# Graph network with GRU and layer norm: add of each edge group split from its matmuls, looser ordering for finishing blocks, one more one-hot buffer

A Trainium2 kernel in raw Bass, reviewed for correctness before it was run.

## The reference

~~~python
import numpy as np
import jax
import jax.numpy as jnp
def _softmax(x, axis=-1):
    return jax.nn.softmax(x, axis=axis)
def _gelu(x):
    return jax.nn.gelu(x, approximate=True)
def _silu(x):
    return jax.nn.silu(x)
def _sigmoid(x):
    return jax.nn.sigmoid(x)
def _layernorm(x, axis=-1, eps=1e-05):
    m = jnp.mean(x, axis=axis, keepdims=True)
    v = jnp.var(x, axis=axis, keepdims=True)
    return (x - m) / jnp.sqrt(v + eps)
def _scatter_add(tgt, idx, src, axis=0):
    return tgt.at[idx].add(src)
def _segment_sum(src, seg, n):
    return jax.ops.segment_sum(src, seg, n)
kernel_name = 'mk_gnn_resnorm_d1_gnn_r8_4d5555'
def setup_inputs(seed: int=0):
    np.random.seed(seed)
    _w = jnp.asarray
    def _rec_inputs():
        import jax
        import jax.numpy as jnp
        _gk = jax.random.key(seed)
        x = -0.000202 + 1 * jax.random.normal(jax.random.fold_in(_gk, 1), (12500, 128), jnp.float32)
        src = jax.random.randint(jax.random.fold_in(_gk, 2), (200000,), 0, 12500, jnp.int32)
        dst = jnp.minimum((12500 * jax.random.uniform(jax.random.fold_in(_gk, 3), (200000,)) ** 2.0).astype(jnp.int32), 99999)
        _o = jnp.argsort(dst, stable=True)
        src = src[_o]
        dst = dst[_o]
        edge_type_9 = jax.random.randint(jax.random.fold_in(_gk, 12), (200000,), 0, 9, jnp.int32)
        return (x, src, dst, edge_type_9)
    x, src, dst, edge_type_9 = _rec_inputs()
    def _L0_gnn_setup():
        import jax, jax.numpy as jnp
        import numpy as np
        NUM_EDGE_TYPES = 8
        HIDDEN = 128
        N_NODES = 6250
        N_EDGES = 75000
        def _gru_cell(x, h, W_ih, W_hh, b_ih, b_hh):
            H = h.shape[-1]
            gi = x @ W_ih.T + b_ih
            gh = h @ W_hh.T + b_hh
            i_r, i_z, i_n = (gi[:, :H], gi[:, H:2 * H], gi[:, 2 * H:])
            h_r, h_z, h_n = (gh[:, :H], gh[:, H:2 * H], gh[:, 2 * H:])
            r = jax.nn.sigmoid(i_r + h_r)
            z = jax.nn.sigmoid(i_z + h_z)
            n = jnp.tanh(i_n + r * h_n)
            return (1.0 - z) * n + z * h
        key = jax.random.key(seed)
        ks = jax.random.split(key, 10)
        H = HIDDEN
        h = jax.random.normal(ks[0], (N_NODES, H), dtype=jnp.float32)
        edge_index = jax.random.randint(ks[1], (2, N_EDGES), 0, N_NODES, dtype=jnp.int32)
        edge_type = jax.random.randint(ks[2], (N_EDGES,), 0, NUM_EDGE_TYPES + 1, dtype=jnp.int32)
        s = 1.0 / np.sqrt(H)
        W_msg = jax.random.uniform(ks[3], (H, H), jnp.float32, -s, s)
        b_msg = jax.random.uniform(ks[4], (H,), jnp.float32, -s, s)
        edge_embed = jax.random.normal(ks[5], (NUM_EDGE_TYPES + 1, H), dtype=jnp.float32)
        W_ih = jax.random.uniform(ks[6], (3 * H, H), jnp.float32, -s, s)
        W_hh = jax.random.uniform(ks[7], (3 * H, H), jnp.float32, -s, s)
        b_ih = jax.random.uniform(ks[8], (3 * H,), jnp.float32, -s, s)
        b_hh = jax.random.uniform(ks[9], (3 * H,), jnp.float32, -s, s)
        return {'h': h, 'edge_index': edge_index, 'edge_type': edge_type, 'num_nodes': N_NODES, 'W_msg': W_msg, 'b_msg': b_msg, 'edge_embed': edge_embed, 'W_ih': W_ih, 'W_hh': W_hh, 'b_ih': b_ih, 'b_hh': b_hh}
    _L0_gnn_all = _L0_gnn_setup()
    _L0_gnn_in = {k: v for k, v in _L0_gnn_all.items() if k in ('W_msg', 'b_msg', 'edge_embed', 'W_ih', 'W_hh', 'b_ih', 'b_hh')}
    del _L0_gnn_all
    return {'x': x, 'src': src, 'dst': dst, 'edge_type_9': edge_type_9, 'L0_gnn_W_msg': _L0_gnn_in['W_msg'], 'L0_gnn_b_msg': _L0_gnn_in['b_msg'], 'L0_gnn_edge_embed': _L0_gnn_in['edge_embed'], 'L0_gnn_W_ih': _L0_gnn_in['W_ih'], 'L0_gnn_W_hh': _L0_gnn_in['W_hh'], 'L0_gnn_b_ih': _L0_gnn_in['b_ih'], 'L0_gnn_b_hh': _L0_gnn_in['b_hh']}
def reference(x, src, dst, edge_type_9, L0_gnn_W_msg, L0_gnn_b_msg, L0_gnn_edge_embed, L0_gnn_W_ih, L0_gnn_W_hh, L0_gnn_b_ih, L0_gnn_b_hh):
    import jax
    import jax.numpy as jnp
    def _L0_gnn_ref(h, edge_index, edge_type, num_nodes, W_msg, b_msg, edge_embed, W_ih, W_hh, b_ih, b_hh):
        import jax, jax.numpy as jnp
        import numpy as np
        NUM_EDGE_TYPES = 8
        HIDDEN = 128
        N_NODES = 6250
        N_EDGES = 75000
        def _gru_cell(x, h, W_ih, W_hh, b_ih, b_hh):
            H = h.shape[-1]
            gi = x @ W_ih.T + b_ih
            gh = h @ W_hh.T + b_hh
            i_r, i_z, i_n = (gi[:, :H], gi[:, H:2 * H], gi[:, 2 * H:])
            h_r, h_z, h_n = (gh[:, :H], gh[:, H:2 * H], gh[:, 2 * H:])
            r = jax.nn.sigmoid(i_r + h_r)
            z = jax.nn.sigmoid(i_z + h_z)
            n = jnp.tanh(i_n + r * h_n)
            return (1.0 - z) * n + z * h
        src = edge_index[0]
        dst = edge_index[1]
        src_h = h[src] @ W_msg.T + b_msg
        emb = edge_embed[jnp.clip(edge_type, 0, NUM_EDGE_TYPES)]
        msg = src_h + emb
        messages = jax.ops.segment_sum(msg, dst, num_segments=num_nodes)
        h_new = _gru_cell(messages, h[:num_nodes], W_ih, W_hh, b_ih, b_hh)
        result = jnp.zeros_like(h).at[:num_nodes].set(h_new)
        return result
    edge_index = jnp.stack([src, dst])
    x = _layernorm(x + _L0_gnn_ref(x, edge_index, edge_type_9, 12500, L0_gnn_W_msg, L0_gnn_b_msg, L0_gnn_edge_embed, L0_gnn_W_ih, L0_gnn_W_hh, L0_gnn_b_ih, L0_gnn_b_hh), axis=-1)
    return x
_drawn_inputs = setup_inputs
def setup_inputs(seed=0):
    import zlib
    import numpy as np
    out = dict(_drawn_inputs(seed))
    spreads = {}
    factors = {'L0_gnn_b_ih': 5.821, 'L0_gnn_b_hh': 7.52}
    for name, (base, spread) in spreads.items():
        noise = np.random.default_rng([zlib.crc32(name.encode()), seed]).standard_normal(out[name].shape)
        drawn = base * np.exp(spread * noise) if base else spread * noise
        out[name] = jnp.asarray(drawn.astype(out[name].dtype))
    for name, factor in factors.items():
        out[name] = (out[name] * factor).astype(out[name].dtype)
    return out
~~~

## The kernel before

This version passed the check below.

Parts that the change does not touch are left out, as marked.

~~~python
import math
import concourse.bass as bass
from concourse import mybir
from contextlib import ExitStack
N, H, E, NT = 12500, 128, 200000, 9
P = 128
G = 4
TILES = 1564
T0 = 476
NG = TILES - T0
GROUPS = NG // G
EP = TILES * P
W = 96
D = 15
NB = 3
DB = D // NB
HI = 98
TAIL = N - (HI - 1) * P
BC = DB * HI
RING = 23
KB = 3
ROUNDS = TILES // RING
GP = 384
DP = 512
BN = 256
LOW0 = 4 * BN
CB0 = 6
DCAP = BN * CB0
R = 13 * BN
NBLK = (N + BN - 1) // BN
ACC = N + 100
DUMP = N
EPS = 1e-5
MARGIN = 130.0
PARTS = 4
XU = 4
UNITS = -(-HI // XU)
PRE = 10
PER = 3
Z0 = 3
SETTLED = 8
LEAD = 5
REST = 8
AHEAD = 3
SWITCH = 18
STEPS = (2, 3)
SHIFT = 3
DW = DCAP + D + 1
XS = 3 * HI * H // 2
# ... lines 50 to 54 left out
ALU = mybir.AluOpType
ACT = mybir.ActivationFunctionType
AX = mybir.AxisListType.X
ET = mybir.EngineType
def place(rank):
    return N * (rank / E) ** 2
def width(g):
    r = min(E, T0 * P + 512 * (g + 1))
    nodes = 512 * 2.0 * N * r / (E * E)
    return min(W, 4 * math.ceil((nodes + 7.0 * math.sqrt(512.0) * nodes / 512 + 4) / 4))
def dense_groups():
    out, t = [], 0
    while t < T0:
        best = 1
        for k in (2, 3, 4, 5, 6, 8, 12, 16):
            r = (t + k) * P
            per_node = E * E / (2.0 * N * r)
            if place(r) - place(t * P) + 5.5 * math.sqrt(P * k) / per_node + 1 <= D - 1:
                best = k
        best = min(best, T0 - t)
        out.append((t, best))
        t += best
    while len(out) % 4:
        i = max(range(len(out)), key=lambda j: out[j][1])
        t, k = out[i]
        out[i:i + 1] = [(t, k - k // 2), (t + k - k // 2, k // 2)]
    return out
DG = dense_groups()
QUADS = len(DG) // 4
def runs():
    out = []
    for j, (t, k) in enumerate(DG):
        if out and out[-1][2] == k:
            out[-1][3] += 1
        else:
            out.append([j, t, k, 1])
    return out
STAGES = ("hh", "ms", "ih", "rz", "t2", "th", "yt", "turn", "bn", "sd", "ln")
SLOTS = (("hh", "ms"), ("ih", "rz"), ("t2", "th", "zero"), ("yt",), ("turn",), ("bn", "sd"), ("ln",))
def dense_units():
    units = []
    for q in range(QUADS + 1):
        for s in range(4):
            if q < QUADS:
                t, k = DG[4 * q + s]
                units += [(0.63, ("B", 4 * q + s, e)) for e in range(t, t + k)]
            if q:
                units.append((1.84, ("F", q - 1, s)))
        if q:
            units.append((0.0, ("A", q - 1)))
    return units
def schedule():
    units = dense_units()
    cost = {"hh": 3.1, "ih": 1.4, "turn": 0.3}
    total = sum(w for w, _ in units) + 4.8 * (NBLK - REST // 3) + 0.5 * (GROUPS - REST - LEAD)
    items, lb, ub, lbd, low, clear, lowd = [], [], [], [], LOW0, LOW0 + Z0 * BN, 0
    first, second, main = list(range(LOW0 // BN)), list(range(LOW0 // BN, CB0)), list(range(CB0, NBLK))
    done, spent, active, late, added = 0, 0.0, [], None, 0
    def pick(g, top):
        if first and (added == QUADS or place(DG[4 * added][0] * P) - MARGIN >= BN * (first[0] + 1)):
            return first.pop(0)
        if late is not None and second:
            return second.pop(0)
        if main and (g >= GROUPS - 1 or top - MARGIN >= BN * (main[0] + 1)):
            return main.pop(0)
        return None
    def step(g, top):
        nonlocal done, low, lowd, clear
        out = []
        for a in list(active):
            slot = a.pop(0)
            for it in slot:
                if it[0] == "zero":
                    clear = max(clear, BN * (it[2] + 1) + R)
            out += slot
            if not a:
                active.remove(a)
        if late is None:
            free = not active
        else:
            free = len(active) < 2 and (not active or len(SLOTS) - len(active[-1]) >= SHIFT - 1)
        b = pick(g, top) if free else None
        if b is not None:
            slots = [[(s, done, b) for s in slot if s != "zero" or b >= CB0] for slot in SLOTS]
            if b >= CB0:
                low = BN * (b + 1)
                if b == CB0:
                    slots[0].insert(0, ("merge",))
                elif (BN * b - LOW0) % R == 0:
                    slots[0].insert(0, ("wrap", b))
            elif b < LOW0 // BN:
                lowd = BN * (b + 1)
            done += 1
            active.append(slots)
        return out
    x = PRE
    for g in range(GROUPS):
        lb.append(float(low))
        ub.append(float(clear - W))
        top = place(min(E, T0 * P + 512 * (g + 1)))
        assert top + MARGIN < clear - W
        chunks = [[("G", g)]]
        for _ in range(PER):
            if x < UNITS + 2:
                chunks.append([("X", x)])
                x += 1
        if Z0 <= g - SETTLED + Z0 < R // BN:
            chunks.append([("clear", g - SETTLED + Z0)])
            clear = LOW0 + BN * (g - SETTLED + Z0 + 1)
        if not units and late is None and low > DCAP:
            late = done
        n = STEPS[late is not None]
        outs = [step(g, top) for _ in range(n)]
        spent += sum(cost.get(it[0], 0.0) for out in outs for it in out) + (0.5 if g >= LEAD else 0.0)
        while units and g >= LEAD and spent <= total * (g - LEAD) / (GROUPS - REST - LEAD):
            w, u = units.pop(0)
            spent += w
            chunks.append([u])
            if u[0] == "A":
                lbd += 4 * [float(lowd)]
                added += 1
        for c in range(n):
            chunks[(len(chunks) * c) // n].extend(outs[c])
        for c in chunks:
            items += c
    assert not units and late is not None and x == UNITS + 2
    while active or first or second or main:
        items += step(GROUPS, N)
    return items, lb, ub, late, lbd
ITEMS, LB, UB, LATE, LBD = schedule()
WG = [width(g) for g in range(GROUPS)]
ORDER = [it[2] for it in ITEMS if it[0] == "hh"]
def updates_before():
    n, out = 0, {}
    for it in ITEMS:
        out[it] = n
        n += {"G": 1, "A": 8, "zero": 1, "clear": 1, "merge": 2, "wrap": 2}.get(it[0], 0)
    return out
BEFORE = updates_before()
def wing(i, slow):
    return 0 if slow or i < LATE else (i - LATE + 1) % 2
def before(i, slow):
    j = i - 1
    while j >= 0 and wing(j, slow) != wing(i, slow):
        j -= 1
    return j + 1
def gnn_kernel(nc, x, xT, srcT, dstT, dstG, dstD, dstE, typT, low, wmT, bmsg, emb, wihT, whhT, bih, bhh, out):
    ctx = ExitStack()
    with ctx:
        def sb(name, shape, dt=F32):
            return ctx.enter_context(nc.sbuf_tensor(name, shape, dt))
        def pb(name, shape):
            return ctx.enter_context(nc.psum_tensor(name, shape, F32))
        def sem(name):
            return ctx.enter_context(nc.semaphore(name))
        mem = sb("mem", [P, XS + 2 * (R + W) + 2 * DW])
        xs = mem[:, 0:XS].bitcast(BF16).rearrange("p (h c f) -> p h c f", c=3, h=HI)
        ring = mem[:, XS:XS + 2 * (R + W)].rearrange("p (a n) -> p a n", a=2)
# ... lines 213 to 220 left out
        typI = bbuf[:, 3100:3100 + TILES].bitcast(I32)
        hiI = bbuf[:, 4664:4664 + T0].bitcast(I32)
        loI = bbuf[:, 4664 + T0:4664 + 2 * T0].bitcast(I32)
        idx = sb("idx", [P, TILES], I32)
        rel = sb("rel", [P, GROUPS, G], F16)
        key = sb("key", [P, T0], F16)
        lo = sb("lo", [P, T0], F16)
        dre = sb("dre", [P, T0], F16)
        typ = sb("typ", [P, TILES], F16)
        gbI = sb("gbI", [1, GROUPS], I32)
        dbI = sb("dbI", [1, len(DG)], I32)
        chk = bbuf[0:1, 0:3 * GROUPS + 3 * len(DG)]
        vi = sb("vi", [1, 8])
        flag = sb("flag", [1, 1], I32)
        dbase = sb("dbase", [P, len(DG)])
        dmax = sb("dmax", [1, len(DG)])
        iota = sb("iota", [P, D * HI], F16)
        iotaF = sb("iotaF", [P, W])
# ... lines 239 to 241 left out
        ohs = sb("ohs", [P, AHEAD, G * W])
        lbF = ohs[0:1, :, :].rearrange("p a w -> p (a w)")[:, 0:3 * GROUPS + len(DG)]
        tohb = sb("tohb", [P, AHEAD, G, NT], BF16)
        ohk = sb("ohk", [P, KB, D * HI], BF16)
        ohl = sb("ohl", [P, KB, P], BF16)
        ohd = sb("ohd", [P, 2, 4, D], BF16)
        tohd = sb("tohd", [P, 2, 4, NT], BF16)
# ... lines 249 to 274 left out
        rs = sb("rs", [P, 2])
        sd = sb("sd", [P, 2])
        x_d = nc.dram_tensor("x_split", (N, 3 * H), BF16, kind="Internal").ap()
        g_d = nc.dram_tensor("g_scratch", (2 * GP,), F32, kind="Internal").ap()
        d_d = nc.dram_tensor("d_scratch", (2 * DP,), F32, kind="Internal").ap()
# ... lines 280 to 289 left out
        names = ("s_idx s_gl s_dl s_dt s_tl s_lb s_w s_io s_id s_d s_mg s_md s_sg s_sd2 s_bg s_bd2 s_fl "
                 "s_used s_oh s_grp s_acc s_ok  s_kd s_bd s_eb s_fd s_toh s_tr s_sl s_main "
                 "s_pm s_ms s_hh s_pg s_rz s_t2 s_n s_y s_pt s_mv s_sd s_ln s_xc s_p1 s_xe s_p2 s_xl s_xw s_nid").split()
        S = {n: sem(n) for n in names}
# ... lines 294 to 304 left out
        def unit(u):
            return u * XU, min((u + 1) * XU, HI)
        def size(b):
            n = min(BN, N - b * BN)
# ... lines 309 to 319 left out
        def _(sp):
            sp.dma_start(gI[:, :, :], dstG).then_inc(S["s_gl"], 16)
            sp.dma_start(dstI, dstT).then_inc(S["s_dt"], 16)
            sp.dma_start(typI, typT).then_inc(S["s_tl"], 16)
            sp.dma_start(lbF, low).then_inc(S["s_lb"], 16)
            def load_x(u):
                if u >= 4:
# ... lines 327 to 372 left out
            for j in range(2):
                sp.wait_ge(s_o[j], 16 * len(ORDER[j::2]))
        @block.gpsimd
        def _(pool):
# ... lines 377 to 404 left out
        def _(v):
# ... lines 406 to 418 left out
            v.tensor_reduce(mm[:, 0, :], gI, AX, ALU.min)
            v.tensor_reduce(mm[:, 1, :], gI, AX, ALU.max).then_inc(S["s_mg"], 1)
            v.wait_ge(S["s_dl"], 16)
            v.tensor_reduce(md[:, 0, :], dI, AX, ALU.min)
            v.tensor_reduce(md[:, 1, :], dI, AX, ALU.max).then_inc(S["s_md"], 1)
            more(v.memset(den[:, :, :], 0.0))
            more(v.memset(ring[:, :, 0:Z0 * BN], 0.0))
# ... lines 426 to 448 left out
            settle()
            c1, c2, c3 = (chk[:, 3 * GROUPS + k * nd:3 * GROUPS + (k + 1) * nd] for k in range(3))
            more(v.tensor_tensor(part(chk, 0, GROUPS), part(chk, 0, GROUPS), part(lbF, 2, GROUPS), ALU.is_ge))
            more(v.tensor_scalar(c1, dmax[:, :], float(DCAP), None, ALU.is_ge))
            more(v.tensor_tensor(c3, part(lbF, 3, nd), dbase[0:1, :], ALU.is_gt))
            link(v.tensor_tensor(c2, dmax[:, :], dbase[0:1, :], ALU.subtract))
            link(v.tensor_scalar(c2, c2, float(D), None, ALU.is_ge))
            link(v.tensor_reduce(vi[:, 0:1], chk, AX, ALU.add))
            v.tensor_copy(flag[:, :], vi[:, 0:1]).then_inc(S["s_fl"], 1)
# ... lines 458 to 461 left out
            for j, t, k, n in runs():
                more(v.tensor_tensor(dre[:, t:t + n * k].rearrange("p (n k) -> p n k", k=k),
                                     dstI[:, NG + t:NG + t + n * k].rearrange("p (n k) -> p n k", k=k),
                                     dbase[:, j:j + n].unsqueeze(2).to_broadcast([P, n, k]), ALU.subtract))
            over = chk[:, 0:GROUPS]
            for _ in range((N - LOW0) // R):
                link(v.tensor_scalar(over, g0, float(LOW0 + R), float(R), ALU.is_ge, ALU.mult))
                link(v.tensor_tensor(g0, g0, over, ALU.subtract))
            more(v.tensor_scalar(gbI[:, :], g0, float(LOW0), None, ALU.subtract))
            more(v.tensor_copy(lo[:, :], loI))
            more(v.scalar_tensor_tensor(out=key[:, :], in0=dre[:, :], scalar=float(HI), in1=hiI,
                                        op0=ALU.mult, op1=ALU.add))
            v.wait_ge(S["s_w"], 16 * 7)
# ... lines 475 to 478 left out
            bad = read_flag(ET.DVE)
            def final(kind, i, b, slow, seen):
                n0, n, q = size(b)
                k = wing(i, slow)
# ... lines 483 to 487 left out
                xx = xb[:, i % 2, 0:n]
                if kind == "t2":
                    v.wait_ge(S["s_rz"], 2 * i + 2)
                    v.wait_ge(S["s_pg"], i + 1)
                    link(v.scalar_tensor_tensor(out=t[:, 0, :], in0=pB[:, 0:n], scalar=bh[:, 2:3],
                                                in1=r[:, 0, :], op0=ALU.add, op1=ALU.mult))
                    v.tensor_tensor(t[:, 1, :], t[:, 0, :], pB[:, BN:BN + n], ALU.add).then_inc(S["s_t2"], 1)
                elif kind == "yt":
                    v.wait_ge(S["s_n"], i + 1)
                    more(v.tensor_tensor(t[:, 0, :], xx, t[:, 2, :], ALU.subtract))
# ... lines 498 to 501 left out
                    v.tensor_tensor(yT[:, 0:n], t[:, 0, :], t[:, 1, :], ALU.add).then_inc(S["s_y"], 1)
                elif kind == "bn":
                    v.wait_ge(S["s_pt"], i + 1)
                    for s in range(2):
# ... lines 506 to 509 left out
                    ins.then_inc(S["s_mv"], 1)
                elif kind == "ln":
                    v.wait_ge(S["s_sd"], i + 1)
                    if i >= 2:
                        v.wait_ge(s_o[i % 2], 16 * (i // 2))
                    link(v.reciprocal(rs[0:q, :], sd[0:q, :]))
                    for s in range(2):
                        ins = v.tensor_scalar(yo[0:q, i % 2, s, :], pC[0:q, BN + s * H:BN + (s + 1) * H],
                                              mv[0:q, s, 0:1], rs[0:q, s:s + 1], ALU.subtract, ALU.mult)
                    ins.then_inc(S["s_ln"], 1)
                    v.wait_ge(S["s_ln"], i + 1)
                elif kind == "zero":
                    v.wait_ge(S["s_pm"], i + 1)
                    v.wait_ge(S["s_acc"], seen)
                    v.memset(ring[:, :, o:o + n], 0.0).then_inc(S["s_acc"], 1)
            linked = cnt[0]
            with v.If(bad == 0):
                settle()
                regs = {}
                def prepare(it):
# ... lines 530 to 540 left out
                    elif it[0] == "B":
                        _, j, e = it
                        b = e % KB
                        if e >= KB:
                            v.wait_ge(S["s_kd"], e - KB + 1)
                        if e % 4 == 0:
                            m = e // 4 % 2
                            v.tensor_tensor(ohd[:, m, :, :], dre[:, e:e + 4].unsqueeze(2).to_broadcast([P, 4, D]),
                                            iota[:, 0:D].unsqueeze(1).to_broadcast([P, 4, D]), ALU.is_equal)
                            v.tensor_tensor(tohd[:, m, :, :],
                                            typ[:, NG + e:NG + e + 4].unsqueeze(2).to_broadcast([P, 4, NT]),
                                            iota[:, 0:NT].unsqueeze(1).to_broadcast([P, 4, NT]), ALU.is_equal)
                        v.tensor_scalar(ohl[:, b, :], iota[:, 0:P], lo[:, e:e + 1], None, ALU.is_equal)
                        v.tensor_scalar(ohk[:, b, :], iota[:, :], key[:, e:e + 1], None,
                                        ALU.is_equal).then_inc(S["s_ok"], 1)
                def load_bases(table, at, k, hi):
                    _, vals = nc.values_load_multi_w_load_instructions(
                        table[0:1, at:at + k], engines=[ET.DVE], min_val=0, max_val=hi,
                        skip_runtime_bounds_check_because="the least destination of a group is a node")
                    return vals
                def consume(it):
                    seen = BEFORE[it]
                    if it[0] == "G":
                        g = it[1]
                        if g % 4 == 0:
                            for j, q in enumerate(load_bases(gbI, g, min(4, GROUPS - g), R - 1)):
                                regs[g + j] = q
                        v.wait_ge(S["s_grp"], g + 1)
                        if seen:
                            v.wait_ge(S["s_acc"], seen)
                        d = ring[:, :, bass.ds(regs[g], WG[g])]
                        v.tensor_tensor(d, d, g2[:, :, 0:WG[g]], ALU.add).then_inc(S["s_acc"], 1)
                    elif it[0] == "clear":
                        if it[1] == Z0:
                            v.wait_ge(S["s_p1"], UNITS)
                        o = it[1] * BN
                        v.memset(ring[:, :, o:o + BN], 0.0).then_inc(S["s_acc"], 1)
                    elif it[0] == "merge":
                        v.wait_ge(S["s_acc"], seen)
                        m = den[:, :, LOW0:DCAP]
                        v.tensor_tensor(m, m, ring[:, :, 0:DCAP - LOW0], ALU.add).then_inc(S["s_acc"], 1)
                        v.wait_ge(S["s_acc"], seen + 1)
                        v.memset(ring[:, :, 0:DCAP - LOW0], 0.0).then_inc(S["s_acc"], 1)
                    elif it[0] == "wrap":
                        v.wait_ge(S["s_acc"], seen)
                        m = ring[:, :, 0:W]
                        v.tensor_tensor(m, m, ring[:, :, R:R + W], ALU.add).then_inc(S["s_acc"], 1)
                        v.wait_ge(S["s_acc"], seen + 1)
                        v.memset(ring[:, :, R:R + W], 0.0).then_inc(S["s_acc"], 1)
                    elif it[0] == "A":
                        q = it[1]
                        bases = load_bases(dbI, 4 * q, 4, DCAP - 1)
                        v.wait_ge(S["s_fd"], q + 1)
                        for s in range(4):
                            v.wait_ge(S["s_acc"], seen + max(0, 2 * s - 1))
                            d = den[:, 0, bass.ds(bases[s], D)]
                            v.tensor_tensor(d, d, psf[:, s * D:(s + 1) * D], ALU.add).then_inc(S["s_acc"], 1)
                            if s:
                                v.wait_ge(S["s_acc"], seen + 2 * s)
                            c = den[0:NT, 1, bass.ds(bases[s], D)]
                            v.tensor_tensor(c, c, cb[:, q % 2, s * D:(s + 1) * D], ALU.add).then_inc(S["s_acc"], 1)
                    elif it[0] in STAGES or it[0] == "zero":
                        final(*it, False, seen)
                ahead = {None: [("G", 0)]}
                for kind, back in (("G", AHEAD - 1), ("B", KB - 1)):
                    own = [it for it in ITEMS if it[0] == kind]
                    for a, it in enumerate(own):
                        if it != ("G", 0):
                            ahead.setdefault(own[a - back] if a >= back else ("G", 0), []).append(it)
                for it in ahead[None]:
                    prepare(it)
                for it in ITEMS:
                    consume(it)
                    for nxt in ahead.get(it, []):
                        prepare(nxt)
            with v.Else():
                cnt[0] = linked
                settle()
                v.wait_ge(S["s_p1"], PRE)
                v.wait_ge(S["s_xe"], PRE - 1)
                v.wait_ge(S["s_xl"], PRE - 2)
                link(v.memset(mem[:, 0:2 * ACC], 0.0))
                v.drain().then_inc(S["s_sl"], 1)
                with v.Fori(0, ROUNDS) as i:
                    for s in range(RING):
                        t = i * RING + s
                        v.wait_ge(S["s_tr"], t + 1)
                        v.tensor_tensor(tohs[:, :], typ[:, bass.ds(t, 1)].to_broadcast([P, NT]),
                                        iotaF[:, 0:NT], ALU.is_equal).then_inc(S["s_toh"], 1)
                        v.wait_ge(S["s_tr"], t + 2)
# ... lines 631 to 640 left out
                for i, b in enumerate(ORDER):
                    for s in STAGES:
                        final(s, i, b, True, 0)
        @block.tensor
        def _(pe):
            def split(t):
                if t < UNITS:
                    h0, h1 = unit(t)
                    m = (h1 - h0) * H
                    pe.wait_ge(s_xd[t % 4], 16 * (t // 4 + 1) + (16 if h1 == HI else 0))
                    if t >= 4:
                        pe.wait_ge(S["s_xl"], t - 3)
                    pe.matmul(xbank[t % 4][:, 0:m], ident[:, :], x1[:, t % 4, 0:m], start=True, stop=True,
                              skip_group_check=True)
                    pe.wait_ge(S["s_xc"], t + 1)
                    pe.matmul(xbank[t % 4][:, 0:m], nid[:, :], xs[:, h0:h1, 0, :], start=False,
                              stop=True, skip_group_check=True).then_inc(S["s_p1"], 1)
                if 1 <= t <= UNITS:
                    h0, h1 = unit(t - 1)
                    m = (h1 - h0) * H
                    pe.wait_ge(S["s_xe"], t)
                    pe.matmul(xbank[(t - 1) % 4][:, 0:m], nid[:, :], xs[:, h0:h1, 1, :], start=False,
                              stop=True, skip_group_check=True).then_inc(S["s_p2"], 1)
            pe.wait_ge(S["s_id"], 2)
# ... lines 665 to 668 left out
            bad = read_flag(ET.PE)
            def final(kind, i, b, slow, seen):
                n0, n, q = size(b)
                xx = xb[:, i % 2, 0:n]
# ... lines 673 to 675 left out
                yT = yTs[w]
                if kind == "hh":
                    if slow:
                        pe.wait_ge(S["s_main"], 1)
                    else:
                        pe.wait_ge(S["s_acc"], seen)
                    o = (n0 - LOW0) % R
                    sums = whole[:, :, n0:n0 + n] if slow else \
                        den[:, :, n0:n0 + n] if b < CB0 else ring[:, :, o:o + n]
                    if p:
                        pe.wait_ge(S["s_ln"], p)
                    if i == 0 and not slow:
                        pe.wait_ge(S["s_xl"], UNITS)
                    if w and p == 0:
                        pe.wait_ge(S["s_eb"], 3 * len(DG))
                    pe.matmul(pC[:, 0:n], wm[:, :], sums[:, 0, :], start=True, stop=False,
                              skip_group_check=True)
                    pe.matmul(pC[:, 0:n], em[:, :], sums[0:NT, 1, :], start=False, stop=True,
                              skip_group_check=True).then_inc(S["s_pm"], 1)
                    pe.wait_ge(s_x[i % 2], 16 * (i // 2 + 1))
# ... lines 696 to 698 left out
                    for k, (bank, o) in enumerate(((pA, 0), (pA, BN), (pB, 0))):
                        pe.matmul(bank[:, o:o + n], whh[:, k * H:(k + 1) * H], xx, start=(o == 0),
                                  stop=(k == 2), skip_group_check=True)
                elif kind == "ih":
                    pe.wait_ge(S["s_ms"], i + 1)
                    for k, (bank, o) in enumerate(((pA, 0), (pA, BN), (pB, BN))):
                        ins = pe.matmul(bank[:, o:o + n], wih[:, k * H:(k + 1) * H], yT[:, 0:n], start=False,
                                        stop=True, skip_group_check=True)
                    ins.then_inc(S["s_pg"], 1)
                elif kind == "turn":
                    pe.wait_ge(S["s_y"], i + 1)
                    yv = yT[:, 0:n].rearrange("f (p s) -> f s p", s=2)
                    for s in range(2):
                        ins = pe.transpose(pC[0:q, BN + s * H:BN + (s + 1) * H], yv[:, s, :], ident[:, :])
                    ins.then_inc(S["s_pt"], 1)
            with pe.If(bad == 0):
                pe.wait_ge(S["s_id"], 2)
                for it in ITEMS:
                    if it[0] == "G":
                        g = it[1]
                        w = WG[g]
                        oh, oh16 = onehots(g)
                        pe.wait_ge(S["s_oh"], g + 1)
                        if g:
                            pe.wait_ge(S["s_acc"], BEFORE[("G", g - 1)] + 1)
                        for j in range(G):
                            p = g * G + j
                            pe.wait_ge(s_g[p % RING], 16 * (p // RING + 1))
                            if g < SWITCH:
                                ins = pe.matmul(g2[:, 0, 0:w], xg32(p % RING), oh[:, j, :], start=(j == 0),
                                                stop=(j == G - 1), skip_group_check=True)
                            else:
                                for c in range(3):
                                    ins = pe.matmul(g2[:, 0, 0:w], xg[:, p % RING, c * H:(c + 1) * H], oh16[:, j, :],
                                                    start=(j == 0 and c == 0), stop=(j == G - 1 and c == 2),
                                                    skip_group_check=True)
                            ins.then_inc(S["s_used"], 1)
                        for j in range(G):
                            ins = pe.matmul(g2[0:NT, 1, 0:w], tohb[:, g % AHEAD, j, :], oh16[:, j, :], start=False,
                                            stop=(j == G - 1), skip_group_check=True)
                        ins.then_inc(S["s_grp"], 1)
                    elif it[0] == "X":
                        split(it[1])
                    elif it[0] == "B":
                        _, j, e = it
                        t_j, k_j = DG[j]
                        first, last = e == t_j, e == t_j + k_j - 1
                        pe.wait_ge(S["s_ok"], e + 1)
                        b = e % KB
                        for i in range(NB):
                            if j and first:
                                pe.wait_ge(S["s_eb"], 3 * (j - 1) + i + 1)
                            pe.matmul(psb[:, i, 0:BC], ohl[:, b, :], ohk[:, b, i * BC:(i + 1) * BC],
                                      start=first, stop=last, skip_group_check=True)
                        pe.matmul(psb[0:NT, 0, BC:BC + D], tohd[:, e // 4 % 2, e % 4, :], ohd[:, e // 4 % 2, e % 4, :],
                                  start=False,
                                  stop=last, skip_group_check=True).then_inc(S["s_kd"], 1)
                    elif it[0] == "F":
                        _, q, f = it
                        if f == 0:
                            pe.wait_ge(S["s_eb"], 3 * (4 * q + 4))
                            if q == 0:
                                pe.wait_ge(S["s_xl"], UNITS)
                            else:
                                pe.wait_ge(S["s_acc"], BEFORE[("A", q - 1)] + 8)
                        for h in range(HI * f // PARTS, HI * (f + 1) // PARTS):
                            kk = P if h < HI - 1 else TAIL
                            for c in range(3):
                                ins = pe.matmul(psf[:, 0:4 * D], xs[0:kk, h, c, :], Bb[q % 2][0:kk, h, :],
                                                start=(h == 0 and c == 0), stop=(h == HI - 1 and c == 2),
                                                skip_group_check=True)
                        if f == PARTS - 1:
                            ins.then_inc(S["s_fd"], 1)
                    elif it[0] in STAGES:
                        final(*it, False, BEFORE[it])
            with pe.Else():
                pe.wait_ge(S["s_id"], 2)
                pe.drain().then_inc(S["s_tr"], 1)
                with pe.Fori(0, ROUNDS) as i:
                    for s in range(RING):
                        t = i * RING + s
                        pe.wait_ge(s_g[s], (i + 1) * 16)
                        pe.wait_ge(S["s_toh"], t + 1)
                        pe.wait_ge(S["s_sl"], t + 1)
                        pe.transpose(g2s[:, 0, :], xg32(s), ident[:, :]).then_inc(S["s_used"], 1)
                        pe.transpose(g2s[0:NT, 1, :], tohs[:, :], ident[:, :]).then_inc(S["s_tr"], 1)
                for i, b in enumerate(ORDER):
                    for s in STAGES:
                        final(s, i, b, True, 0)
        @block.scalar
        def _(act):
            act.dma_start(idx[:, :], srcT).then_inc(S["s_idx"], 16)
            act.dma_start(dI, dstD).then_inc(S["s_dl"], 16)
            act.dma_start(wm[:, :], wmT).then_inc(S["s_w"], 16)
            act.dma_start(em[:, :], emb).then_inc(S["s_w"], 16)
            act.dma_start(bmb[:, :], bmsg.partition_broadcast(NT)).then_inc(S["s_w"], 16)
# ... lines 795 to 798 left out
            def split(t):
                if t < UNITS:
                    h0, h1 = unit(t)
                    act.wait_ge(s_xd[t % 4], 16 * (t // 4 + 1) + (16 if h1 == HI else 0))
                    act.copy(xs[:, h0:h1, 0, :], x1[:, t % 4, 0:(h1 - h0) * H].rearrange("p (h f) -> p h f", f=H)
                             ).then_inc(S["s_xc"], 1)
                for back, c, done, ready in ((1, 1, "s_xe", "s_p1"), (2, 2, "s_xl", "s_p2")):
                    if back <= t < UNITS + back:
                        h0, h1 = unit(t - back)
                        act.wait_ge(S[ready], t - back + 1)
                        act.copy(xs[:, h0:h1, c, :], xbank[(t - back) % 4][:, 0:(h1 - h0) * H]
                                 .rearrange("p (h f) -> p h f", f=H)).then_inc(S[done], 1)
            for t in range(PRE):
                split(t)
            act.wait_ge(S["s_fl"], 1)
            bad = read_flag(ET.Activation)
            def final(kind, i, b, slow):
                n0, n, q = size(b)
                w = wing(i, slow)
                p = before(i, slow)
                pA, _, pC = banks[w]
                rz, tn, msg = rzs[w], tns[w], yTs[w]
                if kind == "ms":
                    act.wait_ge(S["s_pm"], i + 1)
                    if p:
                        act.wait_ge(S["s_pt"], p)
                    if w and p == 0:
                        act.wait_ge(S["s_fd"], QUADS)
                    act.copy(msg[:, 0:n], pC[:, 0:n]).then_inc(S["s_ms"], 1)
                elif kind == "rz":
                    act.wait_ge(S["s_pg"], i + 1)
                    if p:
                        act.wait_ge(S["s_y"], p)
                    for k in range(2):
                        act.activation(rz[:, k, 0:n], pA[:, k * BN:k * BN + n], ACT.Sigmoid,
                                       bias=bs[:, k:k + 1]).then_inc(S["s_rz"], 1)
                elif kind == "th":
                    act.wait_ge(S["s_t2"], i + 1)
                    act.activation(tn[:, 2, 0:n], tn[:, 1, 0:n], ACT.Tanh, bias=bi[:, 2:3]).then_inc(S["s_n"], 1)
                elif kind == "sd":
                    act.wait_ge(S["s_mv"], i + 1)
                    if i:
                        act.wait_ge(S["s_ln"], i)
                    act.activation(sd[0:q, :], mv[0:q, :, 1], ACT.Sqrt, bias=eps[0:q, 0:1]).then_inc(S["s_sd"], 1)
            with act.If(bad == 0):
                for it in ITEMS:
                    if it[0] == "X":
                        split(it[1])
                    elif it[0] == "B":
                        _, j, e = it
                        if e == sum(DG[j]) - 1:
                            q, s = j // 4, j % 4
                            act.wait_ge(S["s_kd"], e + 1)
                            if s == 0 and q >= 2:
                                act.wait_ge(S["s_fd"], q - 1)
                                act.wait_ge(S["s_acc"], BEFORE[("A", q - 2)] + 8)
                            for i in range(NB):
                                o = s * D + i * DB
# ... lines 857 to 861 left out
                    elif it[0] in STAGES:
                        final(*it, False)
            with act.Else():
                for i, b in enumerate(ORDER):
                    for s in STAGES:
                        final(s, i, b, True)
def kernel(x, src, dst, edge_type_9, L0_gnn_W_msg, L0_gnn_b_msg, L0_gnn_edge_embed, L0_gnn_W_ih,
           L0_gnn_W_hh, L0_gnn_b_ih, L0_gnn_b_hh):
    import numpy as np
    import concourse.bacc as bacc
    from concourse.bass_utils import run_bass_kernel_spmd
    cut = T0 * P
    def lay(a):
        return np.ascontiguousarray(a)
# ... lines 876 to 902 left out
    args = [nc.dram_tensor(f"in_{k}", a.shape, mybir.dt.from_np(a.dtype), kind="ExternalInput").ap()
            for k, a in arrays.items()]
    out = nc.dram_tensor("out_0", (N, H), F32, kind="ExternalOutput").ap()
# ... lines 906 to 909 left out
~~~

## The change

The change gives the Vector engine slack between a group's matmuls (`G`) and the add of their PSUM sums into the ring (`GA`), so other work can sit between the two. Unless a `merge` or `wrap` stands before it in the group, a finishing block's first matmul waits only for the updates issued before the current group began, because the schedule picks only blocks that the current group cannot reach. The bound that the kernel checks at run time, `lb`, is now taken after the group's steps so that it covers those blocks. An empty slot before `turn` and a fourth one-hot buffer (`KB = 4`) loosen the pipeline further.

~~~diff
--- before.py
+++ after.py
@@ -17,9 +17,9 @@
 HI = 98
 TAIL = N - (HI - 1) * P
 BC = DB * HI
 RING = 23
-KB = 3
+KB = 4
 ROUNDS = TILES // RING
 GP = 384
 DP = 512
 BN = 256
@@ -89,9 +89,9 @@
         else:
             out.append([j, t, k, 1])
     return out
 STAGES = ("hh", "ms", "ih", "rz", "t2", "th", "yt", "turn", "bn", "sd", "ln")
-SLOTS = (("hh", "ms"), ("ih", "rz"), ("t2", "th", "zero"), ("yt",), ("turn",), ("bn", "sd"), ("ln",))
+SLOTS = (("hh", "ms"), ("ih", "rz"), ("t2", "th", "zero"), ("yt",), (), ("turn",), ("bn", "sd"), ("ln",))
 def dense_units():
     units = []
     for q in range(QUADS + 1):
         for s in range(4):
@@ -114,9 +114,9 @@
         if first and (added == QUADS or place(DG[4 * added][0] * P) - MARGIN >= BN * (first[0] + 1)):
             return first.pop(0)
         if late is not None and second:
             return second.pop(0)
-        if main and (g >= GROUPS - 1 or top - MARGIN >= BN * (main[0] + 1)):
+        if main and (g >= GROUPS or top - MARGIN >= BN * (main[0] + 1)):
             return main.pop(0)
         return None
     def step(g, top):
         nonlocal done, low, lowd, clear
@@ -148,9 +148,8 @@
             active.append(slots)
         return out
     x = PRE
     for g in range(GROUPS):
-        lb.append(float(low))
         ub.append(float(clear - W))
         top = place(min(E, T0 * P + 512 * (g + 1)))
         assert top + MARGIN < clear - W
         chunks = [[("G", g)]]
@@ -163,33 +162,42 @@
             clear = LOW0 + BN * (g - SETTLED + Z0 + 1)
         if not units and late is None and low > DCAP:
             late = done
         n = STEPS[late is not None]
-        outs = [step(g, top) for _ in range(n)]
+        outs = [step(g, place(T0 * P + 512 * g)) for _ in range(n)]
+        lb.append(float(low))
         spent += sum(cost.get(it[0], 0.0) for out in outs for it in out) + (0.5 if g >= LEAD else 0.0)
         while units and g >= LEAD and spent <= total * (g - LEAD) / (GROUPS - REST - LEAD):
             w, u = units.pop(0)
             spent += w
             chunks.append([u])
             if u[0] == "A":
                 lbd += 4 * [float(lowd)]
                 added += 1
+        chunks[min(1, len(chunks) - 1)].append(("GA", g))
         for c in range(n):
-            chunks[(len(chunks) * c) // n].extend(outs[c])
+            chunks[max(min(1, len(chunks) - 1), (len(chunks) * c) // n)].extend(outs[c])
         for c in chunks:
             items += c
     assert not units and late is not None and x == UNITS + 2
+    items.append(("end",))
     while active or first or second or main:
         items += step(GROUPS, N)
     return items, lb, ub, late, lbd
 ITEMS, LB, UB, LATE, LBD = schedule()
 WG = [width(g) for g in range(GROUPS)]
 ORDER = [it[2] for it in ITEMS if it[0] == "hh"]
 def updates_before():
-    n, out = 0, {}
+    n, start, out = 0, 0, {}
     for it in ITEMS:
+        if it[0] in ("G", "end"):
+            start = n
+        if it[0] == "hh":
+            out[("sums", it[1])] = start
         out[it] = n
-        n += {"G": 1, "A": 8, "zero": 1, "clear": 1, "merge": 2, "wrap": 2}.get(it[0], 0)
+        if it[0] in ("merge", "wrap"):
+            start = n + 2
+        n += {"GA": 1, "A": 8, "zero": 1, "clear": 1, "merge": 2, "wrap": 2}.get(it[0], 0)
     return out
 BEFORE = updates_before()
 def wing(i, slow):
     return 0 if slow or i < LATE else (i - LATE + 1) % 2
@@ -559,9 +567,9 @@
                         skip_runtime_bounds_check_because="the least destination of a group is a node")
                     return vals
                 def consume(it):
                     seen = BEFORE[it]
-                    if it[0] == "G":
+                    if it[0] == "GA":
                         g = it[1]
                         if g % 4 == 0:
                             for j, q in enumerate(load_bases(gbI, g, min(4, GROUPS - g), R - 1)):
                                 regs[g + j] = q
@@ -605,9 +613,10 @@
                 for kind, back in (("G", AHEAD - 1), ("B", KB - 1)):
                     own = [it for it in ITEMS if it[0] == kind]
                     for a, it in enumerate(own):
                         if it != ("G", 0):
-                            ahead.setdefault(own[a - back] if a >= back else ("G", 0), []).append(it)
+                            ahead.setdefault((own[a - back] if kind == "B" else ("GA", own[a - back][1])) if a >= back
+                                             else ("G", 0), []).append(it)
                 for it in ahead[None]:
                     prepare(it)
                 for it in ITEMS:
                     consume(it)
@@ -719,9 +728,9 @@
                         w = WG[g]
                         oh, oh16 = onehots(g)
                         pe.wait_ge(S["s_oh"], g + 1)
                         if g:
-                            pe.wait_ge(S["s_acc"], BEFORE[("G", g - 1)] + 1)
+                            pe.wait_ge(S["s_acc"], BEFORE[("GA", g - 1)] + 1)
                         for j in range(G):
                             p = g * G + j
                             pe.wait_ge(s_g[p % RING], 16 * (p // RING + 1))
                             if g < SWITCH:
@@ -769,9 +778,9 @@
                                                 skip_group_check=True)
                         if f == PARTS - 1:
                             ins.then_inc(S["s_fd"], 1)
                     elif it[0] in STAGES:
-                        final(*it, False, BEFORE[it])
+                        final(*it, False, BEFORE[("sums", it[1])] if it[0] == "hh" else 0)
             with pe.Else():
                 pe.wait_ge(S["s_id"], 2)
                 pe.drain().then_inc(S["s_tr"], 1)
                 with pe.Fori(0, ROUNDS) as i:
~~~

## The check

The check is the build for the chip, then a run in the instruction-level simulator with its race detector on. The run must end, and the outputs must be finite and agree with the reference within bounds. The ways it can end:

A. it passes
B. a data race: two accesses to the same memory (SBUF, PSUM or DRAM) that nothing orders, a PSUM bank conflict among them
C. a semaphore race: a wait that different increments can meet, or an increment or clear that is not ordered with a wait and can change what the wait sees
D. deadlock or hang: instructions wait on each other for ever, whether the build finds the cycle, the simulator stops, or the run times out
E. NaN or inf turns up in an output or on the way
F. wrong values: finite, but they differ from the reference by more than the check allows
G. a read of memory that was never written or still holds another tile's data, or an access out of bounds
H. the build refuses the kernel: no space, an operand or instruction that the hardware rules do not allow, or a check of the builder such as low-precision accumulation
I. the chip stops the program with an error

## The review, before the run

**`hh` against the current group's add (least trusted).** PE used to wait for every update listed before `hh`. It now waits for `BEFORE[("sums", i)]`, the count at the last `G` unless a `merge` or `wrap` follows it, so without one it may read `ring[:, :, o:o+n]` while Vector runs `GA(g)`.
- Lower side: picks use `place(T0*P + 512*g)`, the expected first node of group g, less `MARGIN` = 130. The standard deviation is near 18 nodes at worst. `lb.append(float(low))` now follows the steps, so a group starting below a picked block sends the kernel to the slow path.
- Upper side: `ub` is taken before the steps, so it counts only zeros of blocks before b. The add stays below 256·b + R and cannot wrap onto block b.
- The accesses are unordered but disjoint in bytes. This needs a detector that resolves run-time offsets. `clear` waits on `s_p1` at `Z0`, which suggests `x1` lies inside the ring. Early adds already ran beside it in the passing version.
- `GA(g+1)` needs `s_grp`, which PE raises after that `hh`. Safe.

**Other updates between `start` and `hh`.**
- `merge` and `wrap` set `start = n + 2`, and each precedes its `hh` in slot 0. Safe.
- `zero` waits on `s_pm` and touches another block.
- `clear` runs at g = 8..17. The first main block needs a top of 1922, about g = 34.
- `A` in the same group has bases of at least `lowd`, recorded after the steps. Earlier quads are counted in `start`.
- Blocks 4 and 5 and wing 1 start only after `units` is empty. Every `A` then lies before that group's `G`, so Vector's reads of `psf` are ordered too.

**g2 and `s_acc`.** Only Vector raises `s_acc`. `updates_before` counts 1 for `GA` and none for `G`, which matches `consume`. PE `G(g)` waits for `BEFORE[("GA", g - 1)] + 1`, so the single g2 buffer is drained before reuse. `GA` waits for both `s_grp` and `seen`.

**Lookahead.** `prepare(G a)` hangs on `("GA", a-2)`. Group a-2 has finished by then, so slot a % 3 is free. G1 and B0..B2 hang on `("G", 0)`, which consumes nothing now. They run after `settle()`. No `prepare` is lost.

**KB = 4.** B(e) waits for `s_kd >= e-3`. `ohk` slot e % 4 was last read by e-4, which is done. `ohd` and `tohd` half e//4 % 2 was last read by e-8..e-5, also done. PE's next need is prepared three units ahead, and every wait points to an earlier item. No cycle.

**Slots.** Eight slots at two steps per group make four groups per block before `LATE`. At most 64 nodes arrive per group, so lag stays near a block or two. The assertion `top + MARGIN < clear - W` tolerates about 3100 nodes. Slower blocks lower `spent`, so `units` empties no later and `late` is set. After `LATE` the blocks run at least two slots apart. `ln(i-1)` at slot 7 falls in the step where block i is at slot 5 at the latest, before `sd(i)`, which shares `sd` and `mv`.

**Tail.** `("end",)` sets `start` to all updates. `g >= GROUPS` lets the remaining blocks be picked there. PE and Activation skip the new kinds `GA` and `end`, and Vector skips `end`. Stages other than `hh` get 0 on PE, and the shown PE stages do not use it.

**Space.** One more buffer costs 2940 + 256 bytes per partition. `mem` takes 115,072 bytes, and the visible tensors plus likely hidden ones come to roughly 208,000 before the change. The Trainium skill's SBUF page leaves about 208 KiB, or 212,992 bytes, after the descriptor scratch. It probably fits, but the hidden allocations make this the second doubt.

**Numerics and uninitialised reads.** Dtypes, operands and sums are unchanged. Ring and `den` zeroing still precedes each read through `start`.

Chances: A 78%, B 7%, C 1%, D 3%, E 1%, F 2%, G 1%, H 6%, I 1%.

Forecast: A

## The result

The version passed the check.

## Which parts matter

Each of these was run through the same check:

- the change without its part at lines 21 to 93 (from `KB = 3`) of the kernel before: passed the check
- the change without its part at lines 118 to 152 (from `if main and (g >= GROUPS - 1 or top - MARGIN >= BN * (main[0] + 1)):`) of the kernel before: was refused by the build ("AssertionError: in_.size() = 1224, out.size() = 952 in_.shape = (1, 1224), out.shape = (1, 952) /   line 916, in kernel: gnn_kernel(nc, *args, out) /   line 328, in gnn_kernel: @block.sync")
- the change without its part at lines 723 to 773 (from `pe.wait_ge(S["s_acc"], BEFORE[("G", g - 1)] + 1)`) of the kernel before: failed with a data race ("PsumBankConflict: PSUM bank conflict (core 0): DVE READ(psg) and the earlier PE WRITE(psg) both use PSUM bank 4, partitions 0-31, and nothing orders them: the earlier instruction is PE instruction #1161 and engine DVE is only synchronized with PE instructions through #1137. Two engines may not access one 2048-byte PSUM bank within the same 32-partition quadrant at the same time, reads included and whether or not their bytes overlap (here partitions 0-127 on PE and 0-127 on DVE): the bank is one single-ported RAM per partition and the hardware does not ar")

## Why

**What the runs decide.** The full change passes. It also passes without its part at lines 21 to 93, so neither `KB = 4` nor the empty slot is needed for the pass.

**g2, the sharpest place.** PE writes the group's sums into `g2`, Vector adds them into the ring in `GA`, and PE overwrites `g2` for the next group. PE is held by `pe.wait_ge(S["s_acc"], BEFORE[("GA", g - 1)] + 1)`. In `updates_before`, `GA` now counts 1 and `G` counts 0, which matches the one increment in `consume`.

Leaving the key at `("G", g - 1)` failed with `DVE READ(psg)` against an earlier `PE WRITE(psg)`. The old count can now be reached without `GA`. At g = 8 all `X` items are used up (17 of them, three per group, end in group 5), and `g - SETTLED + Z0` is 3. The chunks then begin `G 8`, `clear 3`, and `GA 8` is appended behind `clear 3`. `BEFORE[("G", 8)] + 1` is met by the clear itself, ahead of `GA 8`. The tool names no trip, and group 8 only shows from the schedule that the old count can be met early; it is not a reading of the message.

That part also returned the stages to `BEFORE[it]`. For `hh` this only waits for more earlier updates, so it does not explain the conflict.

**The fast path really ran.** That failing version has the same tables and inputs, and its change lies only in the `bad == 0` branch of PE. A conflict there means the flag was 0, and it is computed the same way in the full change.

**`hh` beside the current add.** On `s_acc`, `hh` waits for the count at the last `G` or `end`, or for the count after a later `merge` or `wrap`, which includes `GA(g)`. Without a `merge` or `wrap` in group g, that wait does not order `hh` with `GA(g)`, and the two must touch different bytes.
- Main blocks are picked with `place(T0 * P + 512 * g)` less `MARGIN`.
- `lb` is appended after the steps, so the bound covers the blocks picked in this group.
- `ub` is taken before the steps, so it cannot yet count the zero of a block whose `hh` falls in this group. The add therefore stays below that block's alias at +R.

With `lb` still taken before the steps, a low group could add into a block while `hh` reads it, and the check would not see it. With the old `g >= GROUPS - 1`, a block could be forced in the last group, and its `hh` could then stand before `end` and not wait for the last add. The later `lb` would then most likely raise the flag and choose the slow path. Neither was run alone.

The run without that part was refused for another reason: restoring the early append without removing the later one makes `lb` 272 entries longer. That is exactly 1224 against 952, so it says nothing about races.

**`A`, `merge`, `wrap`.** An `A` of the same group has bases bounded by `lowd`, recorded after the steps. `merge` and `wrap` move `start` to `n + 2`. `late` is set only when `units` is already empty at a group's head, so every `A` is counted before the first wing-1 `hh`.

**No deadlock.** `prepare` of group a hangs on `("GA", a-2)`, which stands before `G a`. Every printed PE wait on `s_acc` counts items that stand earlier in the list.

**Not settled.** No run isolates the relaxed `hh` wait, the start-of-group pick, or the position of `lb`. How the group bases are compared with `lb` is not fully printed.

## On a chip

The pass covers the inputs of the check and the simulator's ordering rules. Without a `merge` or `wrap` before it, the `hh` wait on `s_acc` does not order its read with the current group's `GA` add, so on a chip the two rest on byte-disjoint ranges and on the run-time flag; this comes from the code. The Trainium skill's PSUM page says that accesses which collide in a bank are not stalled and can end with an error status and wrong data, and no chip run is shown.

## The review in hindsight

The forecast was right. The step that the runs confirm is "PE `G(g)` waits for `BEFORE[("GA", g - 1)] + 1`, so the single g2 buffer is drained before reuse", because the version without that key has a bank conflict. The review closed it in one sentence, correctly, without naming what now stands between `G` and `GA`. The `clear` items of groups 8 to 17 there can meet the old key's count without `GA`.

Its doubt about space is answered by the build. Its doubt about `hh` against the current add was argued from the right lines, `lb` after the steps and `ub` before them, though no run isolates it.

One gap is real: `g >= GROUPS` was noted only as letting the tail be picked. Its effect is that a forced main block is picked only after `end`, so its `hh` wait counts the last group's add.

## What to carry to other kernels

When one scheduled item is split into a producer half and a consumer half, re-check every wait that used the old item's count, and check what else raises the same semaphore between the halves. A wait for count + 1 can be met by an unrelated update, as the schedule shows for the old key, whose run failed with a bank conflict. When a run with a part left out is refused by the build, compare the sizes before reading anything into it: here the refusal was only a table appended to twice.
